# A change to a kernel

A Trainium2 kernel in raw Bass. Each change is traced through the code before it is run; then its result is given, and at the end why.

## The inputs

From the reference program:

~~~python
kernel_name = 'mk_gps_d1_gnn_r32_8f5331'
~~~

The reference program's inputs, by name, type and shape:

~~~text
x: float32 [3125, 256]
src: int32 [53125]
dst: int32 [53125]
L0_gnn_W_qkv: float32 [256, 768]
L0_gnn_b_qkv: float32 [768]
L0_gnn_W_out: float32 [512, 256]
L0_gnn_b_out: float32 [256]
L0_mix_Wq: float32 [256, 256]
L0_mix_bq: float32 [256]
L0_mix_Wk: float32 [256, 256]
L0_mix_bk: float32 [256]
L0_mix_Wv: float32 [256, 256]
L0_mix_bv: float32 [256]
L0_mix_Wfc: float32 [256, 256]
L0_mix_bfc: float32 [256]
L0_ffn_gate_w: float32 [256, 8]
L0_ffn_gate_b: float32 [8]
L0_ffn_w1: float32 [8, 256, 1024]
L0_ffn_b1: float32 [8, 1024]
L0_ffn_w2: float32 [8, 1024, 256]
L0_ffn_b2: float32 [8, 256]
~~~

## The kernel

This version passes the check below. Parts that the changes do not touch are left out, as marked.

~~~python
from contextlib import ExitStack
import concourse.bass as bass
from concourse import mybir
F32 = mybir.dt.float32
F32R = mybir.dt.float32r
BF16 = mybir.dt.bfloat16
I32 = mybir.dt.int32
ALU = mybir.AluOpType
ACT = mybir.ActivationFunctionType
AX = mybir.AxisListType
P = 128
LN_EPS = 1e-5
BIG = 1e30
NAN_TO_NUM = 10000.0
PACK_BITS = 12
# ... lines 16 to 19 left out
CH = 16
# ... lines 21 to 23 left out
class Shapes:
    def __init__(self, x, src, gate_w, w1):
        self.N, self.D = x.shape
# ... lines 27 to 30 left out
        self.DH = self.D // self.H
        self.KD = self.D // P
        self.FT = self.F // P
        self.NB = ceil_div(self.N, P)
        self.NT = self.N - (self.NB - 1) * P
        self.NP = self.NB + self.NB % 2
        self.TE = ceil_div(self.E, P)
        self.TG = ceil_div(self.TE, P)
        self.STEPS = self.TE + self.NB - 1
        self.CJ = ceil_div(self.STEPS, CH)
        self.SPAD = CH * self.CJ
        self.CAP = max(1, -(-5 * self.N // (4 * self.X)))
        assert self.STEPS % U == 0 and self.E % P and self.N < 1 << PACK_BITS
        assert self.SPAD <= self.TG * P and self.SPAD > self.STEPS + 1 and self.CAP <= CAP_ROWS
# ... lines 45 to 49 left out
class Chain:
    def __init__(self, eng, sem, start=0):
        self.eng, self.sem, self.n = eng, sem, start
    def add(self, instruction):
        instruction.then_inc(self.sem, 1)
        self.n += 1
        return self.n
    def settle(self):
        self.eng.wait_ge(self.sem, self.n)
def gps_layer(nc, x, src, dst, W_qkv, b_qkv, W_out, b_out, Wq, bq, Wk, bk, Wv, bv, Wfc, bfc,
# ... lines 60 to 62 left out
    with top:
# ... lines 64 to 68 left out
        t = {
            "ident": keep("ident", [P, P]),
            "ident16": keep("ident16", [P, P], BF16),
            "lane": keep("lane", [P, P]),
            "ones": keep("ones", [P, P]),
# ... lines 74 to 81 left out
        with ExitStack() as first:
            sb, _, _ = allocators(nc, first)
            t["xnT"] = sb("xnT", [P, z.KD, (z.NP + 1) * P])
            t["window"] = sb("window", [1, z.SPAD], I32)
            t["src_step"] = sb("src_step", [P, z.STEPS + 2 * U], I32)
            t["dst_rel"] = sb("dst_rel", [P, z.SPAD])
            t["key"] = sb("key", [P, z.SPAD])
            t["scores"] = sb("scores", [P, z.SPAD, z.H])
# ... lines 90 to 115 left out
def project_stage(nc, z, t, x, src, dst, W_qkv, b_qkv, W_out, b_out, Wq, bq, Wk, bk, Wv, bv, Wfc, bfc,
                  k_tab):
    N, D, H, KD, NB, NP, NT, E = z.N, z.D, z.H, z.KD, z.NB, z.NP, z.NT, z.E
    W3 = 3 * D // 2
    W2 = 2 * D // 2
    TW = z.TG * P
    LEFT = NP
    FULL, TAIL = E // P, E % P
    XPARTS = 4
    XT = ceil_div(NB - 1, XPARTS)
    with ExitStack() as st:
        sb, ps, sem = allocators(nc, st)
        xt = t["x1"]
        stats = sb("stats", [P, NP + 1, 6])
        mv = sb("mv", [P, NP + 1, 2])
        rstd = sb("rstd", [P, NP + 1])
        var_eps = sb("var_eps", [P, NP + 1])
        minus_half = sb("minus_half", [P, NP + 1])
        xn = sb("xn", [P, 2, D + 2])
# ... lines 135 to 140 left out
        dst_rows = sb("dst_rows", [P, z.TG, P], I32)
        src_rows = sb("src_rows", [P, z.TG, P], I32)
        dst_rows_f = sb("dst_rows_f", [P, z.TG, P])
        pack_rows = sb("pack_rows", [P, z.TG, P])
        dstT = sb("dstT", [P, TW])
        packT = sb("packT", [P, TW])
        pack_diff = sb("pack_diff", [P, LEFT + TW])
        below = sb("below", [P, 2, z.TE])
        count = sb("count", [P, NP])
# ... lines 150 to 154 left out
        started = sb("started", [P, z.SPAD])
        step_no = sb("step_no", [P, z.SPAD])
        moved = sb("moved", [P, z.SPAD])
        pack_step = sb("pack_step", [P, z.SPAD])
        pack_i = sb("pack_i", [P, z.SPAD], I32)
        dst_i = sb("dst_i", [P, z.SPAD], I32)
        dst_f = sb("dst_f", [P, z.SPAD])
        win_f = sb("win_f", [P, z.SPAD])
        inside = sb("inside", [P, z.SPAD])
        wk = sb("wk", [P, KD, D])
        wv = sb("wv", [P, KD, D])
        wfc = sb("wfc", [P, KD, D])
        bq_col = sb("bq_col", [P, KD])
        gram = t["gram"]
        ps_T = ps("ps_T", [P, 2, 512])
        ps_G = ps("ps_G", [P, KD, 512])
# ... lines 171 to 177 stand in the diff
        gram_done, qkv_done, qkv_free = sem("gram_done"), sem("qkv_done"), sem("qkv_free")
        q_out, k_out = sem("q_out"), sem("k_out")
        q_split = sem("q_split")
        k_sent = [sem("k_sent0"), sem("k_sent1")]
        k_free = sem("k_free")
        tab, tab_rows, tab_turned, tab_counted = sem("tab"), sem("tab_rows"), sem("tab_turned"), sem("tab_counted")
        tab_started = sem("tab_started")
        w_turned, w_copied, gram_out = sem("w_turned"), sem("w_copied"), sem("gram_out")
# ... lines 186 to 195 stand in the diff
                pool.iota(t["lane"][:, :], [[1, P]], base=0, channel_multiplier=0,
# ... lines 197 to 216 stand in the diff
                                   base=0, pattern=[[-H, CH]], channel_multiplier=1).then_inc(selectors, 1)
                pool.wait_ge(selectors, 2)
                pool.affine_select(out=t["csel"][:, :], in_=t["csel"][:, :], compare_op=ALU.is_ge, fill=0.0,
                                   base=H - 1, pattern=[[H, CH]], channel_multiplier=-1).then_inc(selectors, 1)
                pool.memset(t["hsel"][:, :], 0.0).then_inc(selectors, 1)
                for c in range(CH):
                    pool.wait_ge(selectors, 4 + c)
                    pool.affine_select(out=t["hsel"][:, :], in_=t["hsel"][:, :], compare_op=ALU.not_equal,
                                       fill=1.0, base=-H * c, pattern=[[-1, H]],
                                       channel_multiplier=1).then_inc(selectors, 1)
                pool.wait_ge(ln, 2 * NP + 2)
                pool.tensor_scalar(var_eps[:, :], mv[:, :, 1], LN_EPS, None, ALU.add).then_inc(rooted, 1)
                pool.memset(minus_half[:, :], -0.5).then_inc(rooted, 1)
                pool.wait_ge(rooted, 2)
                pool.tensor_tensor(rstd[:, :], var_eps[:, :], minus_half[:, :], ALU.pow).then_inc(ln, 1)
                pool.sem_inc(q_split, 4)
                with pool.Fori(0, NP // 2) as i:
                    for j in range(2):
                        part = [t["q3"][:, bass.ds(i * (2 * 3 * D) + (3 * j + m) * D, D)] for m in range(3)]
                        pool.wait_ge(q_out, i * 4 + (2 * j + 2))
                        pool.sem_inc(passed, 1)
                        pool.tensor_tensor(q_rest[:, j, :], qf[:, j, :], part[0], ALU.subtract).then_inc(q_split, 1)
                        pool.wait_ge(q_split, i * 6 + (3 * j + 5))
                        pool.tensor_copy(part[1], q_rest[:, j, :]).then_inc(q_split, 1)
                        pool.wait_ge(q_split, i * 6 + (3 * j + 6))
                        pool.sem_inc(passed, 1)
# ... lines 243 to 254 stand in the diff
                        .then_inc(edges_in, 16)
                    sp.dma_start(rows_i[0:FULL - G * P, G, :],
# ... lines 257 to 262 stand in the diff
                        sp.dma_start(k_tab[bass.ds(i * (2 * P) + j * P, P), :], k_out_sb[:, j, :])\
                            .then_inc(k_sent[j], 16)
                        sp.wait_ge(k_sent[j], i * 16 + 16)
                        sp.sem_inc(k_free, 1)
            @block.scalar
            def _(act):
                act.dma_start(wqkv[:, :, :], W_qkv.rearrange("(k p) n -> p k n", p=P)).then_inc(w_in, 16)
                act.dma_start(bqkv[:, :], b_qkv.partition_broadcast(P)).then_inc(w_in, 16)
                for w_sb, w in ((wk, Wk), (wv, Wv), (wfc, Wfc), (t["wq"], Wq), (t["wo_x"], W_out[0:D, :]),
                                (t["wo_msg"], W_out[D:2 * D, :])):
                    act.dma_start(w_sb[:, :, :], w.rearrange("(k p) n -> p k n", p=P)).then_inc(mix_in, 16)
                for r, row in enumerate((bk, bv, bfc, b_out)):
                    act.dma_start(t["mix_rows"][:, r, :], row.rearrange("(a n) -> a n", a=1)).then_inc(mix_in, 16)
                with nc.allow_non_contiguous_dma(reason="256 numbers, one per partition"):
                    act.dma_start(bq_col[:, :], bq.rearrange("(k p) -> p k", p=P)).then_inc(mix_in, 16)
                def copy_turned(tile, slot):
                    act.wait_ge(turned, tile + 1)
                    act.activation(xnT_now[:, slot, :, :], ps_T[:, slot, 0:KD * P].rearrange("p (k c) -> p k c", k=KD),
                                   ACT.Copy).then_inc(xnT_ready, 1)
                    act.activation(t["xnT"][:, :, bass.ds(tile * P, P)],
# ... lines 283 to 289 stand in the diff
                        .then_inc(w_copied, 1)
# ... lines 291 to 296 stand in the diff
                        act.wait_ge(qkv_done, tile + 1)
# ... lines 298 to 303 stand in the diff
                    if i == NB - 1:
                        dve.wait_ge(x_in[XPARTS], 16)
                        dve.wait_ge(cleared, 1)
                    dve.bn_stats(stats[:, i, :], xt[:, i, :]).then_inc(ln, 1)
                dve.wait_ge(ln, NP + 1)
# ... lines 309 to 337 stand in the diff
                c.add(dve.tensor_scalar(count_t[:, :], count_i[:, :], 7, None, ALU.logical_shift_right))
                c.settle()
                c.add(dve.tensor_copy(count[:, :], count_t[:, :]))
                c.settle()
                c.add(dve.scalar_tensor_tensor(out=first_step[:, :], in0=count[:, :], scalar=1.0,
                                               in1=t["lane"][:, 0:NP], op0=ALU.add, op1=ALU.add))
                c.settle()
                c.add(dve.memset(first_step[:, NB - 1:NP], 1e6))
                c.settle()
                c.add(dve.tensor_tensor(first_diag[:, :], first_step[:, :], t["ident"][:, 0:NP], ALU.mult))
                c.settle()
                c.add(dve.tensor_reduce(first_col[:, :], first_diag[:, :], AX.X, ALU.add))
                c.settle()
                dve.tensor_scalar(started[:, :], step_no[:, :], first_col[:, :], None, ALU.is_ge).then_inc(tab_started, 1)
# ... lines 352 to 357 stand in the diff
                dve.wait_ge(w_in, 32)
                with dve.Fori(0, NP // 2) as i:
                    for j in range(2):
                        tile = i * 2 + j
                        dve.wait_ge(gram_done, tile + 1)
                        normalise(tile + 1, (j + 1) % 2)
                        dve.scalar_tensor_tensor(out=moved[:, :], in0=step_no[:, :],
                                                 scalar=first_step[:, bass.ds(tile, 1)],
                                                 in1=pack_diff[:, bass.ds(LEFT - 1 - tile, z.SPAD)],
                                                 op0=ALU.is_ge, op1=ALU.mult).then_inc(tab, 1)
                        dve.wait_ge(tab, i * 4 + (base + 2 * j + 1))
                        dve.tensor_tensor(pack_step[:, :], pack_step[:, :], moved[:, :], ALU.add).then_inc(tab, 1)
# ... lines 370 to 372 left out
                        q16 = t["q3"][:, bass.ds(i * (2 * 3 * D) + 3 * j * D, D)]
                        for part, o, signal in ((0, qf[:, j, :], q_out), (0, q16, q_out),
                                                (1, k_out_sb[:, j, :], k_out)):
                            cols = slice(part * z.DH, (part + 1) * z.DH)
                            dve.tensor_tensor(
                                o.rearrange("p (a h c) -> p a h c", a=2, c=z.DH),
                                ps_qkv[:, j, :, 0:W2].rearrange("p a (h c) -> p a h c", c=2 * z.DH)[:, :, :, cols],
                                bqkv[:, :].rearrange("p (a h c) -> p a h c", a=2, c=3 * z.DH)[:, :, :, cols],
# ... lines 381 to 383 left out
                        dve.wait_ge(tab, i * 4 + (base + 2 * j + 2))
                c = Chain(dve, tab, base + 2 * NP)
                c.add(dve.tensor_copy(pack_i[:, :], pack_step[:, :]))
                c.settle()
                c.add(dve.tensor_scalar(t["src_step"][:, 0:z.SPAD], pack_i[:, :], PACK_BITS, None, ALU.logical_shift_right))
                c.add(dve.tensor_scalar(dst_i[:, :], pack_i[:, :], (1 << PACK_BITS) - 1, None, ALU.bitwise_and))
                c.add(dve.tensor_copy(t["window"][:, :], win_f[0:1, :]))
                c.settle()
                c.add(dve.tensor_copy(dst_f[:, :], dst_i[:, :]))
                c.settle()
                c.add(dve.scalar_tensor_tensor(out=t["dst_rel"][:, :], in0=win_f[:, :], scalar=-float(P),
                                               in1=dst_f[:, :], op0=ALU.mult, op1=ALU.add))
                c.settle()
                c.add(dve.tensor_scalar(inside[:, :], t["dst_rel"][:, :], 0.0, None, ALU.is_ge))
                c.settle()
                c.add(dve.scalar_tensor_tensor(out=inside[:, :], in0=t["dst_rel"][:, :], scalar=float(P),
                                               in1=inside[:, :], op0=ALU.is_lt, op1=ALU.mult))
                c.settle()
                c.add(dve.scalar_tensor_tensor(out=moved[:, :], in0=dst_f[:, :], scalar=1.0,
                                               in1=inside[:, :], op0=ALU.add, op1=ALU.mult))
                c.settle()
                c.add(dve.tensor_scalar(t["key"][:, :], moved[:, :], -1.0, None, ALU.add))
                dve.wait_ge(gram_done, NP + 2)
                dve.tensor_copy(gram[:, :, :], ps_G[:, :, 0:D + 1]).then_inc(gram_out, 1)
            @block.tensor
            def _(pe):
                def turn(tile, slot):
                    pe.wait_ge(xn_ready, tile + 1)
                    for k in range(KD):
                        last = pe.transpose(ps_T[:, slot, k * P:(k + 1) * P], xn[:, slot, k * P:(k + 1) * P],
                                            t["ident"][:, :])
# ... lines 415 to 427 stand in the diff
                        pe.wait_ge(w_copied, n)
                    for ki in range(KD):
                        for ko in range(KD):
# ... lines 431 to 446 stand in the diff
                        tile = i * 2 + j
                        for k in range(KD):
                            last = pe.matmul(ps_G[:, k, 0:D + 2], xn[:, j, k * P:(k + 1) * P], xn[:, j, :],
                                             start=False, stop=False, skip_group_check=True)
                        last.then_inc(gram_done, 1)
                        pe.wait_ge(xnT_ready, tile * 2 + 2)
                        pe.wait_ge(qkv_free, tile + 2)
                        for a in range(2):
                            for k in range(KD):
                                qk_cols = wqkv[:, k, a * W3:(a + 1) * W3].rearrange(
                                    "p (h c) -> p h c", c=3 * z.DH)[:, :, 0:2 * z.DH]
                                last = pe.matmul(ps_qkv[:, j, a, 0:W2].rearrange("p (h c) -> p h c", c=2 * z.DH),
                                                 xnT_now[:, j, k, :], qk_cols, start=(k == 0), stop=(k == KD - 1))
                            if a == 0:
                                turn(tile + 1, (j + 1) % 2)
# ... lines 462 to 466 left out
def score_stage(nc, z, t, k_tab, v_tab, x_buf):
    D, H, KD, NP, STEPS = z.D, z.H, z.KD, z.NP, z.STEPS
# ... lines 469 to 471 left out
    with ExitStack() as st:
        sb, ps, sem = allocators(nc, st)
# ... lines 474 to 492 left out
        with nc.Block() as block:
            @block.sync
            def _(sp):
# ... lines 496 to 501 left out
                with sp.Fori(0, NP) as i:
                    sp.wait_ge(v_ready, i + 2)
                    sp.dma_start(v_tab[bass.ds(i * P, P), :], v_out[:, :]).then_inc(v_sent, 16)
# ... lines 505 to 507 left out
            def _(pool):
                pool.memset(zeros[:, :], 0.0).then_inc(zeroed, 1)
                with pool.Fori(0, STEPS // U) as i:
                    for j in range(U):
# ... lines 512 to 516 left out
                        pool.indirect_dma_start(k_in[:, r, :], None, k_tab,
                                                bass.IndirectOffsetOnAxis(ap=index[:, j:j + 1], axis=0))\
                            .then_inc(k_landed[r // 2], 16)
            @block.scalar
            def _(act):
                for first, count, with_v in loops:
                    at = first * U
                    with act.Fori(0, count) as i:
                        for j in range(U):
                            if with_v and j % HALF == 0:
                                tile = i * 2 + j // HALF
                                act.wait_ge(v_done, i * 2 + (j // HALF + 1))
                                act.activation(xT_v[:, :, :], t["xnT"][:, :, bass.ds(tile * P, P)],
# ... lines 530 to 534 left out
            def _(dve):
                def one_hot(s, slot):
                    dve.tensor_scalar(hot[:, slot, :], t["lane"][:, :], t["dst_rel"][:, bass.ds(s, 1)], None,
                                      ALU.is_equal).then_inc(hot_ready, 1)
                def stage_indices(column, s):
                    dve.tensor_copy(index[:, column:column + HALF], t["src_step"][:, bass.ds(s, HALF)])\
# ... lines 541 to 548 left out
                dve.memset(t["scores"][:, STEPS:z.SPAD, :], 0.0).then_inc(tail_zero, 1)
                for first, count, with_v in loops:
                    at = first * U
                    with dve.Fori(0, count) as i:
                        for j in range(0, U, 2):
# ... lines 554 to 557 left out
                            dve.tensor_tensor(prod[:, a:a + 2, :], k_in[:, r:r + 2, :], ps_q[:, a:a + 2, :],
                                              ALU.mult).then_inc(dot_done, 2)
# ... lines 560 to 562 left out
                            dve.tensor_reduce(t["scores"][:, bass.ds(i * U + (at + j), 2), :],
# ... lines 564 to 567 left out
                            if with_v and j % HALF == HALF // 4 * 4:
# ... lines 569 to 571 left out
                                dve.tensor_tensor(v_out[:, :].rearrange("p (h c) -> p h c", h=H),
                                                  ps_v[:, 0:D].rearrange("p (h c) -> p h c", h=H),
                                                  t["bqkv"][:, :].rearrange("p (h c) -> p h c", h=H)[:, :, 2 * z.DH:],
                                                  ALU.add).then_inc(v_ready, 1)
            @block.tensor
            def _(pe):
                def turn(s, j):
                    pe.wait_ge(hot_ready, s + 1)
                    pe.transpose(ps_hot[:, j % 4, 0:P], hot[:, j % HOTS, :], t["ident16"][:, :]).then_inc(hot_turned, 1)
                pe.sem_inc(v_done, 1)
                turn(0, 0)
                turn(1, 1)
                for first, count, with_v in loops:
                    at = first * U
                    with pe.Fori(0, count) as i:
                        node_tile = load_windows(pe, t["window"], i, z.NB - 1, at)
                        for j in range(U):
                            turn(i * U + (at + j + 2), (j + 2) % U)
                            pe.wait_ge(hotT_ready, i * U + (at + j + 1))
                            pe.wait_ge(dot_done, i * U + (at + j + 1 + KRING - 4))
                            for m in range(3):
                                last = pe.matmul(ps_q[:, j % 4, :], hotT[:, j % 4, :],
                                                 t["q3"][:, bass.ds(node_tile[j] * (3 * D) + m * D, D)],
                                                 start=(m == 0), stop=(m == 2))
                            last.then_inc(q_ready, 1)
                            if with_v and j % HALF == 3:
# ... lines 598 to 600 left out
                                for k in range(KD):
                                    v_cols = t["wqkv"][:, k, :].rearrange("p (h c) -> p h c", h=H)[:, :, 2 * z.DH:]
# ... lines 603 to 605 left out
def load_windows(eng, window, i, highest, at=0):
    regs = [eng.alloc_register(f"window_{at}_{j}") for j in range(U)]
    eng.load(regs, window[0:1, bass.ds(i * U + at, U)])
    return [eng.snap(r, min_val=0, max_val=highest) for r in regs]
def softmax_stage(nc, z, t, v_tab):
    H, CJ, SPAD, D, KD, N = z.H, z.CJ, z.SPAD, z.D, z.KD, z.N
# ... lines 612 to 614 left out
    COEF = 1.0 / z.DH ** 0.5
    assert CJ % GJ == 0
    with ExitStack() as st:
        sb, ps, sem = allocators(nc, st)
# ... lines 619 to 621 left out
        S = sb("S", [P, L])
# ... lines 623 to 655 left out
        with nc.Block() as block:
            @block.gpsimd
            def _(pool):
                pool.memset(count_one[:, :], float(N)).then_inc(mix_const, 1)
# ... lines 660 to 664 left out
                for k in range(KD):
                    pool.tensor_tensor(kvT[:, k, :], vk[:, k, :], t["blockmask"][:, :], ALU.mult)\
                        .then_inc(mix_masked, 1)
            @block.tensor
            def _(pe):
                pe.wait_ge(key_done, 1)
                for n in range(2 * NG):
# ... lines 672 to 676 left out
                    for m in range(GJ):
                        last = pe.transpose(ps_in[:, n % 4, m * P:(m + 1) * P],
                                            cols[:, (n % NG) * GJ + m, :], t["ident"][:, :])
                    last.then_inc(turned_in, 1)
                pe.transpose(ps_small[0:H, 0, 0:P], t["hsel"][:, :], t["ident"][:, :]).then_inc(pe_small, 1)
                pe.wait_ge(mix_const, 1)
                for k in range(KD):
                    pe.transpose(ps_mix[0:1, 0, k * P:(k + 1) * P], gram[:, k, D:D + 1], t["ident"][:, :])
# ... lines 685 to 715 left out
                for i in range(KD):
# ... lines 717 to 719 left out
                    last = pe.matmul(ps_mix[:, i, 0:D], t["ident"][:, :], t["wo_x"][:, i, :], start=False, stop=True)
# ... lines 721 to 724 left out
                for r in range(2, 4):
                    last = pe.matmul(ps_mix[:, 0, 0:D], t["ones"][0:1, :], rows[:, r, :], start=False, stop=(r == 3))
                last.then_inc(mix_pe, 1)
                for g in range(NG):
# ... lines 729 to 731 left out
                    for m in range(GJ):
                        j = g * GJ + m
                        last = pe.transpose(ps_in[:, g % 4, m * P:(m + 1) * P], fwd[:, j * P:(j + 1) * P],
                                            t["ident"][:, :])
# ... lines 736 to 763 left out
            def _(dve):
                c = Chain(dve, v)
# ... lines 766 to 773 left out
                c.add(dve.tensor_tensor(starts[:, 1:L], keyT[:, 1:L], keyT[:, 0:L - 1], ALU.not_equal))
                c.settle()
# ... lines 776 to 783 left out
                c.settle()
                c.add(dve.tensor_copy(ends[:, 3:4], fwd[:, L - 1:L]))
                c.add(dve.tensor_copy(ends[:, 4:5], bwd[:, 0:1]))
                c.settle()
                for a in range(5):
                    c.add(dve.tensor_scalar(wide[:, a, :], t["csel"][:, :], ends[:, a:a + 1], None, ALU.mult))
                dve.wait_ge(pe_small, 1)
                c.add(dve.tensor_copy(hselT[:, :], ps_small[0:H, 0, 0:P]))
                c.settle()
# ... lines 793 to 797 left out
                c.settle()
                c.add(dve.tensor_tensor(seam[:, 1:CH], row[:, 0, 1:CH], row[:, 1, 0:CH - 1], ALU.not_equal))
                c.settle()
                c.add(dve.tensor_scalar(seam_pen[:, :], seam[:, :], -BIG, None, ALU.mult))
                c.add(dve.tensor_tensor(shut[:, 0, :], row[:, 2, :], seam[:, 0:CH], ALU.max))
                c.add(dve.tensor_tensor(shut[:, 1, :], row[:, 2, :], seam[:, 1:CH + 1], ALU.max))
                c.settle()
                c.add(dve.tensor_scalar(shut_pen[:, :, :], shut[:, :, :], -BIG, None, ALU.mult))
                c.settle()
# ... lines 807 to 811 left out
                c.settle()
                c.add(dve.tensor_tensor(carry[:, 0, 1:CH], state[:, 0, 0:CH - 1], seam_pen[:, 1:CH], ALU.add))
                c.add(dve.tensor_tensor(carry[:, 1, 0:CH - 1], state[:, 1, 1:CH], seam_pen[:, 1:CH], ALU.add))
                c.settle()
                dve.sem_inc(swept, 1)
                c.add(dve.tensor_scalar(bwd[:, :], keyT[:, :], ends[:, 0:1], -BIG, ALU.not_equal, ALU.mult))
                c.add(dve.tensor_scalar(pen[:, 0:L], keyT[:, :], ends[:, 1:2], -BIG, ALU.not_equal, ALU.mult))
                dve.wait_ge(pe_small, 3)
                for a in range(2):
                    c.add(dve.tensor_tensor(picked[:, a, :], ps_small[:, 0, a * CH:(a + 1) * CH], t["csel"][:, :],
                                            ALU.mult))
                c.settle()
                c.add(dve.tensor_reduce(carried[:, :], picked[:, :, :], AX.X, ALU.add))
                c.settle()
                c.add(dve.scalar_tensor_tensor(out=fwd[:, :], in0=bwd[:, :], scalar=carried[:, 0:1],
                                               in1=fwd[:, :], op0=ALU.add, op1=ALU.max))
                c.settle()
                c.add(dve.scalar_tensor_tensor(out=fwd[:, :], in0=pen[:, 0:L], scalar=carried[:, 1:2],
                                               in1=fwd[:, :], op0=ALU.add, op1=ALU.max))
                c.settle()
                for g in range(NG):
                    cols = slice(g * GJ * P, (g + 1) * GJ * P)
                    dve.tensor_tensor(S[:, cols], S[:, cols], fwd[:, cols], ALU.subtract).then_inc(shifted, 1)
# ... lines 835 to 840 left out
def gather_v(pool, t, v_tab, r):
    pool.indirect_dma_start(t["v_in"][:, r, :], None, v_tab,
                            bass.IndirectOffsetOnAxis(ap=t["index_v"][:, r:r + 1], axis=0))\
        .then_inc(t["v_landed"][r // 2], 16)
def message_stage(nc, z, t, v_tab):
    D, H = z.D, z.H
# ... lines 847 to 849 left out
    with ExitStack() as st:
        sb, ps, sem = allocators(nc, st)
# ... lines 852 to 860 left out
        with nc.Block() as block:
# ... lines 862 to 876 left out
            def _(act):
                def weights(s, slot):
                    act.activation(weighted[:, slot:slot + 2, D:W], t["scores"][:, bass.ds(s, 2), :], ACT.Copy)\
                        .then_inc(exp_ready, 2)
                def distances(s, slot):
                    for m in range(2):
                        act.activation(far[:, slot + m, :], t["lane"][:, :], ACT.Abs, scale=-1.0,
                                       bias=t["dst_rel"][:, bass.ds(s + m, 1)]).then_inc(far_ready, 1)
                def one_hots(slot):
                    act.activation(hot[:, slot:slot + 2, :], far[:, slot:slot + 2, :], ACT.Relu, scale=-1.0,
                                   bias=t["ones"][:, 0:1]).then_inc(hot_ready, 2)
# ... lines 888 to 900 left out
            def _(dve):
                def weight(s, r, slot):
                    dve.tensor_tensor(weighted[:, slot:slot + 2, 0:D].rearrange("p a (h c) -> p a h c", h=H),
                                      v_in[:, r:r + 2, :].rearrange("p a (h c) -> p a h c", h=H),
                                      t["scores"][:, bass.ds(s, 2), :].unsqueeze(3)
                                      .to_broadcast([P, 2, H, z.DH]), ALU.mult).then_inc(v_used, 2)
# ... lines 907 to 912 left out
                with dve.Fori(0, z.STEPS // U) as i:
                    node_tile = load_windows(dve, t["window"], i, z.NB - 1)
                    for j in range(0, U, 2):
# ... lines 916 to 918 left out
                        if j % HALF == HALF - 2:
                            a = j + 2 - HALF
                            dve.tensor_copy(index[:, a:a + HALF],
                                            t["src_step"][:, bass.ds(i * U + (U + a), HALF)]).then_inc(staged, 1)
                        for m in range(2):
                            dve.wait_ge(summed, i * U + (j + m + 2))
                            dve.wait_ge(added, i * U + (j + m + 4))
                            acc = t["acc"][:, bass.ds(node_tile[j + m], 1), :]
# ... lines 927 to 940 left out
def sublayer_stage(nc, z, t):
    D, H, KD, NB, NP, NT, N = z.D, z.H, z.KD, z.NB, z.NP, z.NT, z.N
    with ExitStack() as st:
        sb, ps, sem = allocators(nc, st)
# ... lines 945 to 949 left out
        part = sb("part", [P, 2, D])
# ... lines 951 to 956 left out
        with nc.Block() as block:
            @block.scalar
            def _(act):
                def copy_turned(tile, slot):
                    act.wait_ge(turned, tile + 1)
                    act.activation(msgT[:, slot, :, :], ps_T[:, slot, 0:KD * P].rearrange("p (k c) -> p k c", k=KD),
                                   ACT.Copy).then_inc(copied, 1)
                    act.activation(xT_now[:, slot, :, :], t["xnT"][:, :, bass.ds(tile * P, P)],
                                   ACT.Copy).then_inc(copied, 1)
                with act.Fori(0, NP // 2) as i:
                    for j in range(2):
                        copy_turned(i * 2 + j, j)
            @block.vector
            def _(dve):
# ... lines 971 to 973 left out
                def finish(i, j):
                    tile = i * 2 + j
                    dve.wait_ge(out_done, tile + 1)
                    dve.tensor_tensor(part[:, j, :], ps_o[:, j, 0:D], t["out_bias"][:, :], ALU.add).then_inc(evac, 1)
                    dve.wait_ge(evac, i * 4 + (2 * j + 5))
                    rows = t["x1"][:, bass.ds(tile, 1), :]
                    dve.tensor_tensor(rows, rows, part[:, j, :].unsqueeze(1), ALU.add).then_inc(evac, 1)
                    dve.wait_ge(evac, i * 4 + (2 * j + 6))
                    dve.sem_inc(passed, 1)
                    dve.bn_stats(t["stats2"][:, bass.ds(tile, 1), :], rows).then_inc(ln2, 1)
# ... lines 984 to 988 left out
            def _(pool):
                def message(tile, slot):
                    pool.tensor_tensor(msg[:, slot, :].rearrange("p (h c) -> p h c", h=H),
                                       t["acc"][:, bass.ds(tile, 1), 0:D].rearrange("p a (h c) -> p (a h) c", h=H),
                                       rden[:, bass.ds(tile, 1), :].rearrange("p a h -> p (a h)").unsqueeze(2)
                                       .to_broadcast([P, H, z.DH]), ALU.mult).then_inc(msg_ready, 1)
# ... lines 995 to 1004 left out
            def _(pe):
                def turn(tile, slot):
                    pe.wait_ge(msg_ready, tile + 1)
                    for k in range(KD):
                        last = pe.transpose(ps_T[:, slot, k * P:(k + 1) * P], msg[:, slot, k * P:(k + 1) * P],
                                            t["ident"][:, :])
                    last.then_inc(turned, 1)
                def tile_sum(i, j, more):
# ... lines 1013 to 1018 left out
                    if more:
                        turn(tile + 1, (j + 1) % 2)
# ... lines 1021 to 1024 left out
                turn(0, 0)
# ... lines 1026 to 1030 left out
def expert_stage(nc, z, t, gate_w, gate_b, w1, b1, w2, b2, x_buf, y_buf, out):
    N, D, KD, NB, NP, NT, X, F, FT, CAP = z.N, z.D, z.KD, z.NB, z.NP, z.NT, z.X, z.F, z.FT, z.CAP
    CT = CAP_ROWS // P
    YT = 4
    groups = [(a, min(a + YT, NB)) for a in range(0, NB, YT)]
    CAPE = CAP + CAP % 2
    FAR = 1 << 20
    with ExitStack() as st:
        sb, ps, sem = allocators(nc, st)
        h = sb("h", [P, NP, D])
        hT = sb("hT", [P, 2, 2 * KD, P])
        mv = sb("mv2", [P, NP, 2])
        rstd = sb("rstd2", [P, NP])
# ... lines 1044 to 1113 left out
        with nc.Block() as block:
            @block.sync
            def _(sp):
                def load_w1(e):
                    sp.dma_start(w1_raw[:, :, :],
                                 w1[bass.ds(e, 1), :, :].rearrange("a (k p) f -> p (a k) f", p=P)).then_inc(w1_in, 16)
                def load_w2(e):
                    sp.dma_start(w2_raw[:, :, :],
                                 w2[bass.ds(e, 1), :, :].rearrange("a (k p) d -> p (a k) d", p=P)).then_inc(w2_in, 16)
                def load_b2(e, slot):
                    sp.dma_start(b2_wide[:, slot, :],
                                 b2[bass.ds(e, 1), :].rearrange("a d -> (a d)").partition_broadcast(P))\
                        .then_inc(b2_in[slot], 16)
                def load_rows(e, slot):
                    sp.dma_start(xb[:, slot, :, :],
                                 x_buf[bass.ds(e * CAP_ROWS, CAP_ROWS), :].rearrange("(c p) d -> p c d", p=P))\
                        .then_inc(xb_in[slot], 16)
                def store_rows(e, slot):
                    sp.dma_start(y_buf[bass.ds(e * CAP_ROWS, CAP_ROWS), :].rearrange("(c p) d -> p c d", p=P),
# ... lines 1133 to 1143 left out
                sp.wait_ge(scattered, 16 * NB)
# ... lines 1145 to 1164 left out
                for g, (a, b) in enumerate(groups):
                    b = min(b, NB - 1)
# ... lines 1167 to 1170 left out
                sp.dma_start(out[(NB - 1) * P:N, :], t["x1"][0:NT, NB - 1, :]).then_inc(out_sent, 16)
                sp.wait_ge(out_sent, 16 * (ceil_div(NB - 1, YT) + 1))
            @block.gpsimd
            def _(pool):
                pool.memset(minus_half[:, :], -0.5).then_inc(rooted, 1)
                pool.wait_ge(ln2, NP)
                pool.tensor_scalar(var_eps[:, :], mv[:, :, 1], LN_EPS, None, ALU.add).then_inc(rooted, 1)
                pool.wait_ge(rooted, 2)
                pool.tensor_tensor(rstd[:, :], var_eps[:, :], minus_half[:, :], ALU.pow).then_inc(rooted, 1)
# ... lines 1180 to 1183 left out
                pool.iota(lane_less[:, :], [[1, X]], base=-X, channel_multiplier=0,
                          allow_small_or_imprecise_dtypes=True).then_inc(ready, 1)
                pool.iota(dropped[:, :], [[P, NP]], base=-N, channel_multiplier=1,
                          allow_small_or_imprecise_dtypes=True).then_inc(ready, 1)
                pool.wait_ge(ready, 6)
                pool.affine_select(out=upper16[:, :], in_=upper16[:, :], compare_op=ALU.is_ge, fill=0.0,
                                   base=0, pattern=[[1, P]], channel_multiplier=-1).then_inc(ready, 1)
                pool.wait_ge(w1_hi_ready, 2)
                pool.tensor_tensor(w1_lo[:, :, :], w1_raw[:, :, :], w1_hi[:, :, :], ALU.subtract).then_inc(w1_split, 1)
                pool.wait_ge(route_done, 1)
                for n in range(NB):
                    pool.indirect_dma_start(x_buf, bass.IndirectOffsetOnAxis(ap=to_row[:, n:n + 1], axis=0),
                                            h[:, n, :], None, bounds_check=X * CAP_ROWS - 1,
                                            oob_is_err=False).then_inc(scattered, 16)
                def low_w2(highs):
                    pool.wait_ge(w2_hi_ready, highs)
                    pool.tensor_tensor(w2_lo[:, :, :], w2_raw[:, :, :], w2_hi[:, :, :], ALU.subtract)\
                        .then_inc(w2_split, 1)
                with pool.Fori(0, X - 1) as i:
                    low_w2(i * 2 + 2)
                    pool.wait_ge(w1_hi_ready, i * 2 + 4)
                    pool.tensor_tensor(w1_lo[:, :, :], w1_raw[:, :, :], w1_hi[:, :, :], ALU.subtract)\
                        .then_inc(w1_split, 1)
                low_w2(2 * X)
                pool.wait_ge(scattered, 16 * NB)
                for slot in range(2):
                    pool.wait_ge(y_sent[slot], 16 * (X // 2))
                for n in range(NB):
                    pool.indirect_dma_start(h[:, n, :], None, y_buf,
                                            bass.IndirectOffsetOnAxis(ap=from_row[:, n:n + 1], axis=0))\
                        .then_inc(y_back[n // YT], 16)
            @block.scalar
            def _(act):
# ... lines 1217 to 1236 left out
                def hidden(i, j, more):
                    for f in range(FT):
# ... lines 1239 to 1241 left out
                        act.activation(hid[:, f % 2, 0:CAP], ps_h[:, f % 2, 0:CAP], ACT.Relu,
                                       bias=b1T[:, bass.ds(i * (2 * FT) + (j * FT + f), 1)]).then_inc(hid_ready, 1)
# ... lines 1244 to 1264 left out
            def _(dve):
                dve.sem_inc(y_ready, 1)
                for n in range(NP):
                    dve.bn_aggr(mv[:, n, :], t["stats2"][:, n, :]).then_inc(ln2, 1)
# ... lines 1269 to 1271 left out
                with dve.Fori(0, NP) as i:
                    dve.tensor_scalar(h[:, bass.ds(i, 1), :], t["x1"][:, bass.ds(i, 1), :], mv[:, bass.ds(i, 1), 0],
                                      rstd[:, bass.ds(i, 1)], ALU.subtract, ALU.mult).then_inc(h_ready, 1)
# ... lines 1275 to 1280 left out
                c = Chain(dve, r)
                def wide(a):
                    return a.unsqueeze(2).to_broadcast([P, NP, X])
                def run(instruction):
                    c.add(instruction)
                    c.settle()
                run(dve.tensor_reduce(top[:, :], logits[:, :, :], AX.X, ALU.max))
                dve.tensor_tensor(logits[:, :, :], logits[:, :, :], wide(top[:, :]), ALU.subtract).then_inc(exps, 1)
# ... lines 1289 to 1293 left out
                run(dve.tensor_tensor(is_top[:, :, :], is_top[:, :, :],
                                      lane_less[:, :].unsqueeze(1).to_broadcast([P, NP, X]), ALU.mult))
# ... lines 1296 to 1328 left out
                def expert(i, j, more):
                    for f in range(FT):
# ... lines 1331 to 1334 left out
                        dve.tensor_tensor(hid_lo[:, f, :], hid[:, f % 2, :], hid_hi[:, f, :],
                                          ALU.subtract).then_inc(hid_split, 1)
# ... lines 1337 to 1366 left out
            def _(pe):
                pe.wait_ge(small_in, 48)
                pe.transpose(ps_y[:, 0, 0:X * FT], b1_rows[:, :], t["ident"][0:X * FT, 0:X * FT]).then_inc(b1_turned, 1)
                def turn(pair):
                    for m in range(2):
                        pe.wait_ge(h_ready, pair * 2 + m + 1)
                        for k in range(KD):
                            last = pe.transpose(ps_T[:, pair % 2, (m * KD + k) * P:(m * KD + k + 1) * P],
                                                h[:, pair * 2 + m, k * P:(k + 1) * P], t["ident"][:, :])
                    last.then_inc(turned, 1)
# ... lines 1377 to 1451 left out
~~~

## The check

Each version is built for the chip and then run in the instruction-level simulator with its race detector on. The run must end, and the outputs must be finite and agree with the reference within bounds. A version can fail by a data race, a semaphore race, a deadlock, NaN or inf, wrong values, a read of memory that it has not written, or a refusal by the build. The simulator fills memory that was never written with NaN and refuses most reads of bytes that still belong to an earlier tile.

## Change 1, to the kernel above

~~~diff
--- before.py
+++ after.py
@@ -171,7 +171,7 @@
         ps_qkv = ps("ps_qkv", [P, 2, 2, 512])
         rooted = sem("rooted")
         passed = sem("passed")
-        cleared, consts, selectors = sem("cleared"), sem("consts"), sem("selectors")
+        cleared, eyes, consts, selectors = sem("cleared"), sem("eyes"), sem("consts"), sem("selectors")
         x_in = [sem(f"x_in{part}") for part in range(XPARTS + 1)]
         w_in, mix_in, edges_in = sem("w_in"), sem("mix_in"), sem("edges_in")
         ln, xn_ready, turned, xnT_ready = sem("ln"), sem("xn_ready"), sem("turned"), sem("xnT_ready")
@@ -186,10 +186,16 @@
         with nc.Block() as block:
             @block.gpsimd
             def _(pool):
+                pool.memset(src_rows[:, :, :], 0).then_inc(cleared, 1)
+                pool.memset(dst_rows[:, :, :], (1 << PACK_BITS) - 1).then_inc(cleared, 1)
+                for eye in (t["ident"], t["ident16"]):
+                    pool.memset(eye[:, :], 0.0).then_inc(eyes, 1)
+                pool.wait_ge(eyes, 2)
+                for eye in (t["ident"], t["ident16"]):
+                    pool.affine_select(out=eye[:, :], in_=eye[:, :], compare_op=ALU.not_equal, fill=1.0,
+                                       base=0, pattern=[[-1, P]], channel_multiplier=1).then_inc(eyes, 1)
                 pool.memset(xt[:, NB - 1:NP + 1, :], 0.0).then_inc(cleared, 1)
-                pool.memset(src_rows[:, :, :], 0).then_inc(cleared, 1)
                 pool.memset(t["src_step"][:, z.SPAD:], 0).then_inc(cleared, 1)
-                pool.memset(dst_rows[:, :, :], (1 << PACK_BITS) - 1).then_inc(cleared, 1)
                 pool.memset(xn[:, :, D:D + 2], 1.0).then_inc(consts, 1)
                 pool.memset(t["ones"][:, :], 1.0).then_inc(consts, 1)
                 pool.memset(zrow[:, :], 0.0).then_inc(consts, 1)
@@ -197,20 +203,14 @@
                           allow_small_or_imprecise_dtypes=True).then_inc(consts, 1)
                 pool.iota(step_no[:, :], [[1, z.SPAD]], base=0, channel_multiplier=0,
                           allow_small_or_imprecise_dtypes=True).then_inc(consts, 1)
-                pool.memset(t["ident"][:, :], 0.0).then_inc(consts, 1)
-                pool.memset(t["ident16"][:, :], 0.0).then_inc(consts, 1)
                 pool.memset(t["blockmask"][:, :], 0.0).then_inc(consts, 1)
                 pool.memset(pack_diff[:, 0:LEFT], 0.0).then_inc(consts, 1)
                 pool.memset(count[:, :], 0.0).then_inc(consts, 1)
-                pool.wait_ge(consts, 10)
-                for eye in (t["ident"], t["ident16"]):
-                    pool.affine_select(out=eye[:, :], in_=eye[:, :], compare_op=ALU.not_equal, fill=1.0,
-                                       base=0, pattern=[[-1, P]], channel_multiplier=1).then_inc(consts, 1)
                 for g in range(P // z.DH):
                     a = g * z.DH
-                    pool.wait_ge(consts, 12 + g)
+                    pool.wait_ge(consts, 8 + g)
                     pool.memset(t["blockmask"][a:a + z.DH, a:a + z.DH], 1.0 / N).then_inc(consts, 1)
-                pool.wait_ge(consts, 12 + P // z.DH)
+                pool.wait_ge(consts, 8 + P // z.DH)
                 pool.memset(t["csel"][:, :], 1.0).then_inc(selectors, 1)
                 pool.wait_ge(selectors, 1)
                 pool.affine_select(out=t["csel"][:, :], in_=t["csel"][:, :], compare_op=ALU.is_ge, fill=0.0,
@@ -243,12 +243,7 @@
                         pool.tensor_tensor(part[2], q_rest[:, j, :], part[1], ALU.subtract).then_inc(q_split, 1)
             @block.sync
             def _(sp):
-                for part in range(XPARTS):
-                    a, b = part * XT, min((part + 1) * XT, NB - 1)
-                    sp.dma_start(xt[:, a:b, :], x[a * P:b * P, :].rearrange("(t p) d -> p t d", p=P))\
-                        .then_inc(x_in[part], 16)
-                sp.wait_ge(cleared, 4)
-                sp.dma_start(xt[0:NT, NB - 1, :], x[(NB - 1) * P:N, :]).then_inc(x_in[XPARTS], 16)
+                sp.wait_ge(cleared, 2)
                 for rows_i, edges in ((dst_rows, dst), (src_rows, src)):
                     G = FULL // P
                     sp.dma_start(rows_i[:, 0:G, :], edges[0:G * P * P].rearrange("(g p e) -> p g e", g=G, e=P))\
@@ -257,6 +252,12 @@
                                  edges[G * P * P:FULL * P].rearrange("(p e) -> p e", e=P)).then_inc(edges_in, 16)
                     sp.dma_start(rows_i[FULL - G * P:FULL - G * P + 1, G, 0:TAIL],
                                  edges[FULL * P:E].rearrange("(p e) -> p e", e=TAIL)).then_inc(edges_in, 16)
+                for part in range(XPARTS):
+                    a, b = part * XT, min((part + 1) * XT, NB - 1)
+                    sp.dma_start(xt[:, a:b, :], x[a * P:b * P, :].rearrange("(t p) d -> p t d", p=P))\
+                        .then_inc(x_in[part], 16)
+                sp.wait_ge(cleared, 4)
+                sp.dma_start(xt[0:NT, NB - 1, :], x[(NB - 1) * P:N, :]).then_inc(x_in[XPARTS], 16)
                 with sp.Fori(0, NP // 2) as i:
                     for j in range(2):
                         sp.wait_ge(k_out, i * 2 + j + 1)
@@ -283,7 +284,6 @@
                                    ps_T[:, slot, 0:KD * P].rearrange("p (k c) -> p k c", k=KD),
                                    ACT.Copy).then_inc(xnT_ready, 1)
                 act.sem_inc(xnT_ready, 1)
-                copy_turned(0, 0)
                 for n, w_t in enumerate((t["wkT"], t["wvT"], t["wfcT"])):
                     act.wait_ge(w_turned, n + 1)
                     act.activation(w_t[:, :, :].rearrange("p k n -> p (k n)"), ps_qkv[:, 1, 1, :], ACT.Copy)\
@@ -291,6 +291,7 @@
                 for k in range(KD):
                     act.activation(t["bq_wide"][:, k, :], t["ones"][:, :], ACT.Copy, scale=bq_col[:, k:k + 1])\
                         .then_inc(w_copied, 1)
+                copy_turned(0, 0)
                 with act.Fori(0, NP // 2) as i:
                     for j in range(2):
                         tile = i * 2 + j
@@ -298,6 +299,26 @@
                         copy_turned(tile + 1, (j + 1) % 2)
             @block.vector
             def _(dve):
+                def normalise(tile, slot):
+                    dve.tensor_scalar(xn[:, slot, 0:D], xt[:, bass.ds(tile, 1), :], mv[:, bass.ds(tile, 1), 0],
+                                      rstd[:, bass.ds(tile, 1)], ALU.subtract, ALU.mult).then_inc(xn_ready, 1)
+                c = Chain(dve, tab)
+                dve.wait_ge(edges_in, 96)
+                c.add(dve.tensor_copy(dst_rows_f[:, :, :], dst_rows[:, :, :]))
+                dve.scalar_tensor_tensor(out=pack_rows[:, :, :], in0=src_rows[:, :, :], scalar=float(1 << PACK_BITS),
+                                         in1=dst_rows[:, :, :], op0=ALU.mult, op1=ALU.add).then_inc(tab_rows, 1)
+                dve.wait_ge(tab_turned, 1)
+                c.add(dve.tensor_copy(dstT[:, :], ps_qkv[:, 0, 0, 0:TW]))
+                c.add(dve.tensor_copy(packT[:, :], ps_qkv[:, 0, 1, 0:TW]))
+                c.settle()
+                for b in range(1, NB):
+                    c.add(dve.tensor_scalar(below[:, b % 2, :], dstT[:, 0:z.TE], float(P * b), None, ALU.is_lt,
+                                            ALU.add, accum_out=count[:, b - 1:b]))
+                    if b % 2 == 0:
+                        c.settle()
+                c.add(dve.tensor_tensor(pack_diff[:, LEFT:LEFT + TW - 1], packT[:, 0:TW - 1], packT[:, 1:TW],
+                                        ALU.subtract))
+                c.add(dve.tensor_copy(pack_step[:, :], packT[:, 0:z.SPAD]))
                 for i in range(NP + 1):
                     if i % XT == 0 and i < NB - 1:
                         dve.wait_ge(x_in[i // XT], 16)
@@ -309,29 +330,7 @@
                 for i in range(NP + 1):
                     dve.bn_aggr(mv[:, i, :], stats[:, i, :]).then_inc(ln, 1)
                 dve.wait_ge(ln, 2 * NP + 2)
-                dve.wait_ge(ln, 2 * NP + 3)
-                dve.wait_ge(consts, 12 + P // z.DH)
-                def normalise(tile, slot):
-                    dve.tensor_scalar(xn[:, slot, 0:D], xt[:, bass.ds(tile, 1), :], mv[:, bass.ds(tile, 1), 0],
-                                      rstd[:, bass.ds(tile, 1)], ALU.subtract, ALU.mult).then_inc(xn_ready, 1)
-                normalise(0, 0)
-                c = Chain(dve, tab)
-                dve.wait_ge(edges_in, 96)
-                c.add(dve.tensor_copy(dst_rows_f[:, :, :], dst_rows[:, :, :]))
-                dve.scalar_tensor_tensor(out=pack_rows[:, :, :], in0=src_rows[:, :, :], scalar=float(1 << PACK_BITS),
-                                         in1=dst_rows[:, :, :], op0=ALU.mult, op1=ALU.add).then_inc(tab_rows, 1)
-                dve.wait_ge(tab_turned, 1)
-                c.add(dve.tensor_copy(dstT[:, :], ps_qkv[:, 0, 0, 0:TW]))
-                c.add(dve.tensor_copy(packT[:, :], ps_qkv[:, 0, 1, 0:TW]))
-                c.settle()
-                for b in range(1, NB):
-                    c.add(dve.tensor_scalar(below[:, b % 2, :], dstT[:, 0:z.TE], float(P * b), None, ALU.is_lt,
-                                            ALU.add, accum_out=count[:, b - 1:b]))
-                    if b % 2 == 0:
-                        c.settle()
-                c.add(dve.tensor_tensor(pack_diff[:, LEFT:LEFT + TW - 1], packT[:, 0:TW - 1], packT[:, 1:TW],
-                                        ALU.subtract))
-                c.add(dve.tensor_copy(pack_step[:, :], packT[:, 0:z.SPAD]))
+                dve.wait_ge(consts, 8 + P // z.DH)
                 dve.wait_ge(tab_counted, 1)
                 c.add(dve.tensor_copy(count_i[:, :], ps_qkv[:, 1, 0, 0:NP]))
                 c.settle()
@@ -352,6 +351,8 @@
                 dve.wait_ge(tab_counted, 2)
                 c.add(dve.tensor_copy(win_f[:, :], ps_qkv[:, 1, 0, 0:z.SPAD]))
                 c.settle()
+                dve.wait_ge(ln, 2 * NP + 3)
+                normalise(0, 0)
                 dve.sem_inc(k_free, 2)
                 dve.sem_inc(qkv_free, 3)
                 base = c.n
@@ -415,13 +416,19 @@
                     last.then_inc(turned, 1)
                 pe.sem_inc(qkv_done, 1)
                 pe.sem_inc(gram_done, 1)
-                pe.wait_ge(consts, 12 + P // z.DH)
-                turn(0, 0)
+                pe.wait_ge(eyes, 4)
                 pe.wait_ge(tab_rows, 1)
                 for r, edge_rows in enumerate((dst_rows_f, pack_rows)):
                     for g in range(z.TG):
                         last = pe.transpose(ps_qkv[:, 0, r, g * P:(g + 1) * P], edge_rows[:, g, :], t["ident"][:, :])
                 last.then_inc(tab_turned, 1)
+                pe.wait_ge(consts, 8 + P // z.DH)
+                pe.wait_ge(tab, 3 + NB - 1)
+                pe.matmul(ps_qkv[:, 1, 0, 0:NP], t["ones"][:, :], count[:, :], start=True, stop=True)\
+                    .then_inc(tab_counted, 1)
+                pe.wait_ge(tab_started, 1)
+                pe.matmul(ps_qkv[:, 1, 0, 0:z.SPAD], t["ones"][0:NP, :], started[0:NP, :], start=True, stop=True)\
+                    .then_inc(tab_counted, 1)
                 pe.wait_ge(mix_in, 16 * 11)
                 for n, w_sb in enumerate((wk, wv, wfc)):
                     if n:
@@ -431,16 +438,11 @@
                             last = pe.transpose(ps_qkv[:, 1, 1, ki * D + ko * P:ki * D + (ko + 1) * P],
                                                 w_sb[:, ko, ki * P:(ki + 1) * P], t["ident"][:, :])
                     last.then_inc(w_turned, 1)
-                pe.wait_ge(w_copied, 3)
-                pe.wait_ge(tab, 3 + NB - 1)
-                pe.matmul(ps_qkv[:, 1, 0, 0:NP], t["ones"][:, :], count[:, :], start=True, stop=True)\
-                    .then_inc(tab_counted, 1)
-                pe.wait_ge(tab_started, 1)
-                pe.matmul(ps_qkv[:, 1, 0, 0:z.SPAD], t["ones"][0:NP, :], started[0:NP, :], start=True, stop=True)\
-                    .then_inc(tab_counted, 1)
                 for k in range(KD):
                     pe.matmul(ps_G[:, k, 0:D + 2], zrow[:, 0:P], zrow[:, 0:D + 2], start=True, stop=False,
                               skip_group_check=True)
+                turn(0, 0)
+                pe.wait_ge(w_copied, 3)
                 pe.wait_ge(w_in, 32)
                 with pe.Fori(0, NP // 2) as i:
                     for j in range(2):
~~~

### Trace

1. Hunks, in order.
 - Hunk 1 adds semaphore `eyes`.
 - Hunk 2 (pool) puts the `src_rows` and `dst_rows` memsets first on `cleared`, then the two identities on `eyes`. The memsets of `xt` and `t["src_step"]` become `cleared` increments 3 and 4.
 - Hunk 3 (pool) renumbers `consts` from 12 to 8, because four identity increments leave it.
 - Hunks 4 and 5 (sync) send the edge DMAs first after `cleared >= 2`; the `x` DMAs follow.
 - Hunks 6 and 7 (scalar) move `copy_turned(0, 0)` behind the three weight copies and `bq_wide`.
 - Hunks 8 to 10 (vector) put the edge table (`dst_rows_f`, `pack_rows`, `dstT`, `packT`, `below`, `count`, `pack_diff`, `pack_step`) before the layer-norm statistics. The `consts` wait now follows the statistics, and `normalise(0, 0)` follows `win_f`.
 - Hunks 11 and 12 (tensor) start edge transposes after `eyes >= 4`, move the `consts` wait and the two count matmuls ahead of the weight turns, and place `turn(0, 0)` after the zeroing matmuls.

2. `eyes`. Two memsets give 2, `pool.wait_ge(eyes, 2)` holds the selects, and the two `affine_select`s give 4. `pe.wait_ge(eyes, 4)` needs every increment there is, so the value has one meaning. The edge transposes read `t["ident"]` behind it. The vector read of `t["ident"][:, 0:NP]` for `first_diag` comes after `tab_turned`, which comes after that wait. Identity ordering holds.

3. `consts`. Printed increments: `xn` 1, `ones` 2, `zrow` 3, the `lane` iota 4, `step_no` 5, `blockmask` 6, `pack_diff` 7, `count` 8. For g=0 the wait is 8, for g=1 it is 9, and the final value is 8 + P // z.DH. All three rewritten waits use that total, so the arithmetic agrees.

4. `cleared`. Does `sp.wait_ge(cleared, 2)` mean the two row memsets? They are pool's first two increments, and the `xt` memset is issued after a wait on `eyes`, behind the same queue. Each Pool core takes its share of instructions in order, and an instruction completes when all eight cores are done, as the Trainium skill's GPSIMD page describes, so a later memset cannot complete ahead of an earlier one. The value 2 covers both row buffers. The vector `dve.wait_ge(cleared, 1)` formerly named the `xt` memset and now names `src_rows`. The wait beside it, `dve.wait_ge(x_in[XPARTS], 16)`, is met by a DMA issued after `sp.wait_ge(cleared, 4)`, so the `xt` memset is still ordered before `bn_stats` of tile NB-1.

5. Vector edge table: what has vector waited for before each first write?
 - `dve.wait_ge(edges_in, 96)`: six DMAs of 16, issued after `cleared >= 2`. This covers the reads of `dst_rows` and `src_rows`.
 - `dve.wait_ge(tab_turned, 1)`: tensor transposes, issued after `eyes >= 4` and `tab_rows >= 1`.
 So at the `below` loop vector is ordered after exactly pool's two row memsets and its four identity instructions. It has no wait on `consts`: the old `dve.wait_ge(consts, 12 + P // z.DH)` stood ahead of this block, and its replacement `dve.wait_ge(consts, 8 + P // z.DH)` stands after the statistics.

6. Which buffers of the block does pool write under `consts`? Two.
 - `pool.memset(pack_diff[:, 0:LEFT], 0.0)` against vector's `pack_diff[:, LEFT:LEFT + TW - 1]`: columns 0 to NP-1 against NP upward. Disjoint, and the first read of the low columns is in the loop after the `consts` wait.
 - `pool.memset(count[:, :], 0.0).then_inc(consts, 1)` against `accum_out=count[:, b - 1:b]` for b = 1 to NB-1. First trip b=1 writes column 0, a middle trip b=2 writes column 1, the last writes column NB-2. The memset covers every column 0 to NP-1, so each trip writes bytes the memset also writes.

7. Does any chain order those two writes? The memset of `count` is pool's eighth `consts` instruction, after the `eyes` selects, the `xt` and `src_step` memsets, three constants, two iotas, `blockmask` and `pack_diff`. Its only signal is `consts`. Tensor waits on `consts` only after `last.then_inc(tab_turned, 1)`, so `tab_turned` does not carry it. Sync waited only for `cleared >= 2` before the edge DMAs. Nothing vector has observed at b=1 includes the memset, and nothing holds the memset until vector is done. The engines are independent processors unless a semaphore joins them, as the Trainium skill's architecture page states. The two writes are unordered in both directions. If the memset landed late, finished counts would become zero; if it landed early, as DMA latency makes likely, the numbers would survive, but the pair remains a write-write race.

8. Tensor order. Matmul on `count` waits `consts` and `tab >= 3 + NB - 1`: the chain adds 1 (`dst_rows_f`), 2 and 3 (`dstT`, `packT`), then NB-1 trips, so the total fits. That wait orders the read after both writers but does not order the writers with each other. `started` reads `step_no` after vector's `consts` wait.

9. PSUM. `ps_qkv` is [P, 2, 2, 512] fp32, so each last index pair is one 2 KiB bank. The count matmuls use (1,0) and the weight turns use (1,1). Vector reading `win_f` from (1,0) while tensor turns weights into (1,1) touches different banks. The second count matmul into (1,0) waits `tab_started`, raised after `count_i` was read. The loop's first writes to (0,·) wait `qkv_free >= 2`, given by `dve.sem_inc(qkv_free, 3)` after `win_f` settles; (1,1) is covered by `pe.wait_ge(w_copied, 3)`.

10. Deadlock: vector waits `tab_counted >= 2` before `normalise(0, 0)`. Tensor gives both before `turn(0, 0)` waits `xn_ready`. Scalar's weight copies wait `w_turned`, given before `turn(0, 0)`, and only then does scalar wait `turned >= 1`. Pool's `rstd` waits `ln >= 2 * NP + 2`, which vector reaches without pool's later work. No cycle appears. Scalar's `bq_wide` reads `t["ones"]` after `w_turned`, which follows tensor's `consts` wait.

11. Weighing. The counts, banks and waits of the moved blocks hold. The one fault is the lost order between pool's whole-tile memset of `count` and vector's `accum_out` writes. It is unordered on every schedule, so a detector based on ordering should report it early in the first stage, before any value could go wrong. The forecast is a data race on `count`.

Verdict before the run: it fails with a data race (chance of passing: 5 in 100).

### Result

The version failed with a data race.

~~~text
RaceCondition: Single-core race (core 0)
WRITE(count) without proper synchronization with prior op WRITE(count) which is Pool instruction #21, but this WRITE is only synchronized with Pool instructions through #11.
Prior Instruction I-72 :  PL Memset out=[dt.float32@count_set:[[26, 128], [1, 26]]] mode=Const constant=0  update:S[consts]++1
Current Instruction I-356 : DVE TensorScalarPtr wait:S[tab]>=3 out=[dt.float32@below_set+416:[[832, 128], [1, 416]], dt.float32@count_set:[[26, 128], [1, 1]]] in=[dt.float32@dstT_set:[[512, 128], [1, 416]], 128] op0=AluOpType.is_lt reverse0=False op1=AluOpType.add reverse1=False apply_transpose=False is_tensor_scalar_addr=False is_scalar_tensor_tensor=False is_tensor_tensor_scan=False negate_second_output=False  update:S[tab]++1
~~~

## Trying a fix

Steps 6 and 7 found it. Pool #21 (I-72) is the `count` memset; #11 is the second identity select, reached through `tab_turned`. I-356 is trip b=1, with `tab>=3`. Vector's existing `consts` wait must precede the `below` loop; nothing in Pool's order needs changing.

~~~diff
--- before.py
+++ after.py
@@ -312,4 +312,5 @@
                 c.add(dve.tensor_copy(packT[:, :], ps_qkv[:, 0, 1, 0:TW]))
                 c.settle()
+                dve.wait_ge(consts, 8 + P // z.DH)
                 for b in range(1, NB):
                     c.add(dve.tensor_scalar(below[:, b % 2, :], dstT[:, 0:z.TE], float(P * b), None, ALU.is_lt,
@@ -331,5 +332,4 @@
                     dve.bn_aggr(mv[:, i, :], stats[:, i, :]).then_inc(ln, 1)
                 dve.wait_ge(ln, 2 * NP + 2)
-                dve.wait_ge(consts, 8 + P // z.DH)
                 dve.wait_ge(tab_counted, 1)
                 c.add(dve.tensor_copy(count_i[:, :], ps_qkv[:, 1, 0, 0:NP]))
~~~

The wait needs every `consts` increment, so the `count` memset precedes all trips. Later vector reads of `lane`, `step_no` and low `pack_diff` stay covered. Pool reaches that total before its first printed wait on vector, so no cycle arises, and no semaphore total changes. The race stopped the run early, so a fault in the moved layer norm, weight turns or `turn(0, 0)` could have stayed hidden; the recount of those counts and banks finds none. Chance of passing: 90 in 100.

The patched version passed the check.

The pass confirms that ordering the loop after the `count` memset clears the race; the patched version was not run on a chip. It cures the fault but adds more order than needed: the loop also waits for the memsets of `1.0 / N` into `blockmask`, which Pool issues after the `count` memset. The iotas stand ahead of the `count` memset in Pool's queue, so they are not the excess. The sentence that the existing wait "must precede the `below` loop" is stricter than the rule: `dve.wait_ge(consts, 8)` there would do, because Pool itself waits for 8 before it adds more to `consts`. A separate signal for the `count` memset, waited for there, would do as well. So would moving that memset ahead of the identity selects, with its increment on `eyes` and the counts renumbered, because `tab_turned` would then carry it. Neither the wait for 8 nor the move onto `eyes` was run.

## Why change 1 failed

Before the change, `dve.wait_ge(consts, 12 + P // z.DH)` stood in front of this block and protected the pair.

The deciding rule is in the Trainium skill's architecture page: engines are ordered only by semaphores, and unsynced access to the same memory is a real hazard. A chip could be harmed: a late memset would zero finished counts. The latency of the edge DMAs probably makes that order unlikely.

The trace in hindsight. The forecast was right, and by the true cause. Steps 5 to 7 decided it, and they hold. Step 1 misdescribes one move: tensor's `consts` wait already stood ahead of the weight turns, and the change moved it later, behind the edge transposes. Step 5's list ends at the second identity select, and ten Pool instructions follow it up to the `count` memset, the gap between the message's two numbers. The first run stopped at that pair and left the closures of steps 2 to 4 and 8 to 10 open. The patched version ran to the end and passed, so no deadlock, second race or wrong value showed in the moved blocks with the `consts` wait in its earlier place.

To carry over. When a block moves ahead of a wait on another engine's initialisation, list each buffer that block reads or writes, accumulator outputs included. For each one whose same bytes the other engine initialises, find the chain of semaphores that orders the access after that write.
